# A change to a kernel

A Trainium2 kernel in Tile for eight cores. Each change is traced through the code before it is run; then its result is given, and at the end why.

## The inputs

From the reference program:

~~~python
kernel_name = 'mk_recurrent_d2_jaxref_r8_56ee85'
~~~

The reference program's inputs, by name, type and shape, before any split over the cores:

~~~text
L0_attn_x: bfloat16 [4, 1024, 128]
L0_attn_Wq: bfloat16 [128, 128]
L0_attn_Wk: bfloat16 [128, 128]
L0_attn_Wv: bfloat16 [128, 128]
L0_attn_Wproj: bfloat16 [128, 128]
L0_attn_lq1: bfloat16 [8]
L0_attn_lk1: bfloat16 [8]
L0_attn_lq2: bfloat16 [8]
L0_attn_lk2: bfloat16 [8]
L0_ffn_w_gate: bfloat16 [352, 128]
L0_ffn_w_up: bfloat16 [352, 128]
L0_ffn_w_down: bfloat16 [128, 352]
L1_attn_Wq: bfloat16 [128, 128]
L1_attn_Wk: bfloat16 [128, 128]
L1_attn_Wv: bfloat16 [128, 128]
L1_attn_Wo: bfloat16 [128, 128]
L1_attn_norm_const: bfloat16 [1, 16, 1, 1]
L1_ffn_wg: bfloat16 [8, 128]
L1_ffn_w1: bfloat16 [8, 256, 128]
L1_ffn_w3: bfloat16 [8, 256, 128]
L1_ffn_w2: bfloat16 [8, 128, 256]
~~~

## The kernel

This version passes the check below. Parts that the changes do not touch are left out, as marked.

~~~python
import math
import numpy as np
import ml_dtypes
import concourse.bass as bass
from concourse import mybir
ACT = mybir.ActivationFunctionType
ALU = mybir.AluOpType
AX = mybir.AxisListType
F32 = mybir.dt.float32
F16 = mybir.dt.float16
BF = mybir.dt.bfloat16
I32 = mybir.dt.int32
LAMBDA_INIT = 0.8 - 0.6 * math.exp(-0.3 * 4)
RMS_EPS = float(np.finfo(np.float32).eps)
# ... lines 15 to 17 left out
def input_shard_spec():
    return {
        "L0_attn_x": (("core_a", "core_b"), None, None),
        "L0_ffn_w_gate": (ALL, None),
        "L0_ffn_w_up": (ALL, None),
        "L0_ffn_w_down": (ALL, None),
        "L1_ffn_w1": (ALL, None, None),
        "L1_ffn_w3": (ALL, None, None),
        "L1_ffn_w2": (ALL, None, None),
    }
def _tables():
    inv_freq = 1.0 / 10000.0 ** (np.arange(0, 8, 2, dtype=np.float32) / 8)
    fr = np.outer(np.arange(1024, dtype=np.float32), inv_freq)
    cos, sin = np.cos(fr), np.sin(fr)
    dyn = np.zeros((2, 128, 12 * 128 + 128 + 64), np.float16)
    p = np.arange(128)
    for h in range(2):
        own = np.where(p < 64, 2 * p + h, 2 * (p - 64) + 1 - h)
        for j in range(4):
            for s in range(3):
                tok = (2 * j + s) * 128 + own if s < 2 else 2 * (128 * j + p) + h
                b = (3 * j + s) * 64
                dyn[h, :, b : b + 64] = np.tile(np.repeat(cos[tok], 4, axis=1), (1, 4))
                dyn[h, :, 768 + b : 832 + b] = np.tile(np.repeat(sin[tok], 4, axis=1), (1, 4))
        dyn[h, own, 1536 + p] = 1.0
        q = 2 * np.arange(64) + h
        dyn[h, :, 1664:1728] = np.where(own[:, None] <= q[None, :], 0.0, -30000.0)
    return dyn
def kernel(tc, ins, outs):
    nc = tc.nc
    V, S, T, P = nc.vector, nc.scalar, nc.tensor, nc.gpsimd
    I = ins
    out = outs[0]
    dyn_d = nc.inline_tensor(_tables(), name="dyn_tab")
    stat = np.zeros((128, 128 + 4 + 128), np.float32)
    stat[:, :128] = np.eye(128)
    pp_ = np.arange(128)
    for i in range(4):
# ... lines 56 to 63 stand in the diff
        wk = es.enter_context(tc.sbuf_pool(name="work", bufs=2))
# ... lines 65 to 71 stand in the diff
        def wt(shape, dt, name, bufs=None):
            return wk.tile(shape, dt, name=name, tag=name, **({"bufs": bufs} if bufs else {}))
# ... lines 74 to 79 stand in the diff
            if op1 is None:
                E.tensor_scalar(out=out, in0=a, scalar1=s1, scalar2=None, op0=op0)
            else:
                E.tensor_scalar(out=out, in0=a, scalar1=s1, scalar2=s2, op0=op0, op1=op1)
        def stt(out, a, s, b, op0, op1, acc=None):
            V.scalar_tensor_tensor(out=out, in0=a, scalar=s, in1=b, op0=op0, op1=op1, accum_out=acc)
        def rsqrt(dst, x, n, iters=2, tag="rs"):
            y = wt([128, n], I32, tag + "y")
            a = wt([128, n], F32, tag + "a")
            ts(V, y[:], x.bitcast(I32), 1, ALU.logical_shift_right)
            ts(V, y[:], y[:], -1.0, ALU.mult, RSQRT_MAGIC, ALU.add)
            yf = y[:].bitcast(F32)
            for it in range(iters):
                tt(V, a[:], yf, yf)
                stt(a[:], a[:], -0.5, x, ALU.mult, ALU.mult)
                stt(dst if it == iters - 1 else yf, a[:], 1.5, yf, ALU.add, ALU.mult)
        x = I["L0_attn_x"]
# ... lines 97 to 155 stand in the diff
                V.bn_stats(out=st[:, k, :], in_=src(k))
            v2 = wt([128, n], F32, tag + "v", 1)
            if n <= 3:
                ag = wt([128, n, 2], F32, tag + "ag", 1)
                for k in range(n):
                    V.bn_aggr(out=ag[:, k, :], in_=st[:, k, :])
                V.tensor_copy(out=mu, in_=ag[:, :, 0])
                ts(V, v2[:], ag[:, :, 1], 1e-5, ALU.add)
            else:
                me, mo = st[:, :, 1], st[:, :, 4]
                d = wt([128, n], F32, tag + "d", 1)
                tt(V, mu, me, mo, ALU.add)
                ts(V, mu, mu, 0.5, ALU.mult)
                tt(V, d[:], me, mo, ALU.subtract)
                tt(V, v2[:], st[:, :, 2], st[:, :, 5], ALU.add)
                tt(V, d[:], d[:], d[:])
                ts(V, v2[:], v2[:], 1.0 / 128, ALU.mult, 1e-5, ALU.add)
                stt(v2[:], d[:], 0.25, v2[:], ALU.mult, ALU.add)
            rsqrt(rstd, v2[:], n, 2, tag + "r")
        xn = ct([128, 8, 128], F16, "xn")
        mu = ct([128, 8], F32, "mu")
        rs = ct([128, 8], F32, "rs")
        def ln_keys(lo, hi):
            layernorm_stats(lambda k: xk[:, lo + k, :], hi - lo, mu[:, lo:hi], rs[:, lo:hi], f"ln{lo}")
            for k in range(lo, hi):
# ... lines 181 to 208 stand in the diff
        vp = ct([128, 8, 8, 17], F16, "vp")
        P.memset(vp[:], 1.0)
        def chunk(j):
            t = pm([128, 2, 128], F16)
# ... lines 213 to 226 stand in the diff
            sq = wt([128, 3, 128], F32, "sq")
            S.copy(qk[:], qk_ps[:])
            S.activation(sq[:], qk_ps[:], ACT.Square)
            S.copy(vp[:, 2 * j : 2 * j + 2, :, 0:16], v_ps[:].rearrange("p k (h e) -> p k h e", e=16))
            yield
            ss = wt([128, 3, 16], F32, "ss")
            V.tensor_reduce(out=ss[:], in_=sq[:].rearrange("p s (g d i) -> p (s g) i d", d=8, i=4), axis=AX.X, op=ALU.add)
            ts(V, ss[:], ss[:], 0.125, ALU.mult, RMS_EPS, ALU.add)
            rih = wt([128, 12, 4], F16, "rih")
            rsqrt(rih[:].rearrange("p a b -> p (a b)"), ss[:].rearrange("p s h -> p (s h)"), 48, 2, "rq")
            yield
            qg = qk[:].rearrange("p s (g d i) -> p (s g) d i", d=8, i=4)
            tt(V, qg, qg, rih[:].unsqueeze(2).to_broadcast([128, 12, 8, 4]))
            cosb = dyn[:, 192 * j : 192 * j + 192].rearrange("p (a c) -> p a c", c=16)
            sinb = dyn[:, 768 + 192 * j : 960 + 192 * j].rearrange("p (a c) -> p a c", c=16)
            qv = qk[:].rearrange("p s (g t c) -> p (s g) t c", t=2, c=16)
            ra = wt([128, 12, 2, 16], F16, "ra")
            rb = wt([128, 12, 2, 16], F16, "rb")
            tt(V, ra[:], qv, cosb.unsqueeze(2).to_broadcast([128, 12, 2, 16]))
            tt(V, rb[:, :, 0, :], qv[:, :, 1, :], sinb)
            tt(V, rb[:, :, 1, :], qv[:, :, 0, :], sinb)
            y = wt([128, 12, 2, 16], F16, "yr")
            tt(V, y[:, :, 0, :], ra[:, :, 0, :], rb[:, :, 0, :], ALU.add)
            tt(V, y[:, :, 1, :], ra[:, :, 1, :], rb[:, :, 1, :], ALU.subtract)
# ... lines 251 to 257 stand in the diff
        def attention(j):
            o = psO.tile([128, 272], F32, name=f"o{j}", tag="o")
            for kb in range(2 * j + 2):
                half = kb == 2 * j + 1
                w = 64 if half else 128
                pt = pts.tile([128, 16, 128], F16, name=f"pt{j}_{kb}", tag="pt")
                for hf in range(2):
                    s = psS.tile([128, 2, 512], F32, name=f"s{j}_{kb}_{hf}", tag="s")
                    for gg in range(2):
                        g = 2 * hf + gg
                        T.matmul(s[:, gg, 0 : 4 * w], lhsT=kT[32 * g : 32 * g + 32, kb, :],
# ... lines 269 to 275 stand in the diff
                for sh in range(16):
                    T.matmul(o[128 - w : 128, 17 * sh : 17 * sh + 17], lhsT=pt[:, sh, 0:w], rhs=vp[:, kb, sh // 2, :],
                             start=kb == 0 and sh == 0, stop=kb == 2 * j + 1 and sh == 15, skip_group_check=True)
                yield
            o3 = o[:].rearrange("p (s e) -> p s e", e=17)
            rl = wt([128, 16], F32, "rl")
            V.reciprocal(rl[:], o3[:, :, 16])
            tt(V, rl[:], rl[:], lamv[:].rearrange("p a b -> p (a b)"))
# ... lines 284 to 307 stand in the diff
        rsq = ct([128, 4], F32, "rsq")
        xnq = ct([128, 4, 128], F32, "xnq")
        xqq = ct([128, 4, 128], F32, "xqq")
        def ffn_in():
            layernorm_stats(lambda k: xq[:, k, :], 4, muq[:], rsq[:], "lq")
            yield
            for j in range(4):
# ... lines 315 to 346 stand in the diff
            yield
        x1 = ct([128, 4, 128], F32, "x1")
        def finish0(j):
            E = V if j == 3 else P
            on = onorm[j]
            od = wt([128, 8, 16], F32, "od")
            ov = on[:].rearrange("p (a b) e -> p a b e", b=2)
            tt(E, od[:], ov[:, :, 0, :], ov[:, :, 1, :], ALU.add)
            sq = wt([128, 8, 16], F32, "osq")
            tt(E, sq[:], od[:], od[:])
            yield
            var = wt([128, 8], F32, "ovar")
            V.tensor_reduce(out=var[:], in_=sq[:], axis=AX.X, op=ALU.add)
            ts(V, var[:], var[:], 1.0 / 16, ALU.mult, 1e-5, ALU.add)
            rv = wt([128, 8], F32, "orv")
            rsqrt(rv[:], var[:], 8, 2, "ro")
            yield
# ... lines 364 to 370 stand in the diff
            sp = pm([128, 128], F32)
            T.matmul(sp[:], lhsT=oT[:], rhs=wprT[:], start=True, stop=True)
            sg = wt([128, 128], F32, "sg")
            stt(sg[:], sp[:], 0.25 * (1.0 - LAMBDA_INIT), g4[:, j, :], ALU.mult, ALU.mult)
            tt(E, x1[:, j, :], sg[:], xq[:, j, :], ALU.add)
            yield
        qnT = ct([128, 4, 128], F16, "qnT")
# ... lines 378 to 386 stand in the diff
            layernorm_stats(lambda k: x1[:, j, :], 1, mu1[:], rs1[:], "l1")
            xn1 = wt([128, 128], F16, "xn1")
# ... lines 389 to 395 stand in the diff
            lg = pm([128, 8], F32)
            T.matmul(lg[:], lhsT=xT, rhs=wgT[:], start=True, stop=True)
            l = wt([128, 8], F32, "lg")
            V.tensor_copy(out=l[:], in_=lg[:])
            m8 = wt([128, 8], F32, "m8")
            V.max(out=m8[:], in_=l[:])
            df = wt([128, 1], F32, "df")
            tt(V, df[:], m8[:, 0:1], m8[:, 1:2], ALU.subtract)
            th = wt([128, 1], F32, "thr")
            S.activation(th[:], df[:], ACT.Tanh, scale=0.5)
            wa = wt([128, 2], F32, "wa")
# ... lines 407 to 418 stand in the diff
            sq = wt([128, 2, 128], F32, "sq1")
            S.activation(sq[:], qkv[:, 0:2, :], ACT.Square)
            S.copy(v1[:, j, :], qkv[:, 2, :])
            ss = wt([128, 2, 16], F32, "ss1")
            V.tensor_reduce(out=ss[:], in_=sq[:].rearrange("p s (h d) -> p s h d", d=8), axis=AX.X, op=ALU.add)
            ts(V, ss[:], ss[:], 1e-24, ALU.max)
            ri = wt([128, 32], F32, "ri1")
            rsqrt(ri[:], ss[:].rearrange("p s h -> p (s h)"), 32, 2, "r1")
            yield
# ... lines 428 to 532 stand in the diff
        def gather(dst, src, pattern):
            with tc.collective(replica_groups=RG, shared_outs=[dst], sems=1) as cc:
                (recv,) = cc.sems
# ... lines 536 to 558 stand in the diff
                    pass
        def mix(main, fillers, per=1):
            f = (s_ for g in fillers for s_ in g)
            for _ in main:
                for _ in range(per):
                    next(f, None)
# ... lines 565 to 596 stand in the diff
        kpair = kev[:, bass.ds(b2, 2), :]
        tt(V, kvs[:], kpair[:, 0, :], kpair[:, 1, :], ALU.add)
        mp = pm([128, 128], F32)
        T.matmul(mp[:], lhsT=kvs[:], rhs=woTs[:], start=True, stop=True)
        M = ct([128, 128], F16, "M")
        V.tensor_copy(out=M[:], in_=mp[:])
        for hh in range(2):
            sp = pm([128, 2, 128], F32)
            for k in range(2):
                T.matmul(sp[:, k, :], lhsT=qnT[:, 2 * hh + k, :], rhs=M[:], start=True, stop=True)
            fo = ct([128, 2, 128], F32, f"fo{hh}")
            tt(V, fo[:], sp[:], gg1[:, 2 * hh : 2 * hh + 2, :])
            ob = ct([128, 2, 128], BF, f"ob{hh}")
# ... lines 610 to 617 stand in the diff
~~~

## The check

Each version is built for the chip and then run in the instruction-level simulator with its race detector on. The run must end, and the outputs must be finite and agree with the reference within bounds. A version can fail by a data race, a semaphore race, a deadlock, NaN or inf, wrong values, a read of memory that it has not written, or a refusal by the build. The simulator fills memory that was never written with NaN and refuses most reads of bytes that still belong to an earlier tile. Tile gives a tile its slot at its first write; tiles of one tag take their slots in the order in which the code first writes them, while other ready work may be reordered; a deadlock over slots is found when the kernel is built.

## Change 1, to the kernel above

~~~diff
--- before.py
+++ after.py
@@ -56,8 +56,8 @@
         stat[:, 128 + i] = (pp_ % 4 == i)
     stat[:, 132:260] = (pp_[:, None] // 8 == pp_[None, :] // 8)
     stat_d = nc.inline_tensor(stat, name="stat_tab")
-    idb_d = nc.inline_tensor(np.eye(128).astype(ml_dtypes.bfloat16), name="idb_tab")
-    idh_d = nc.inline_tensor(np.eye(128).astype(np.float16), name="idh_tab")
+    eyes = np.concatenate([np.eye(128).astype(ml_dtypes.bfloat16).view(np.float16), np.eye(128).astype(np.float16)], axis=1)
+    eyes_d = nc.inline_tensor(eyes, name="eye_tab")
     import contextlib
     with contextlib.ExitStack() as es:
         cp = es.enter_context(tc.sbuf_pool(name="const", bufs=1))
@@ -65,7 +65,8 @@
         pts = es.enter_context(tc.sbuf_pool(name="pts", bufs=3))
         psS = es.enter_context(tc.psum_pool(name="psS", bufs=2))
         psO = es.enter_context(tc.psum_pool(name="psO", bufs=1))
-        psM = es.enter_context(tc.psum_pool(name="psM", bufs=3))
+        psM = es.enter_context(tc.psum_pool(name="psM", bufs=2))
+        psF = es.enter_context(tc.psum_pool(name="psF", bufs=1))
         cnt = [0]
         def ct(shape, dt, name):
             return cp.tile(shape, dt, name=name)
@@ -74,6 +75,9 @@
         def pm(shape, dt):
             cnt[0] += 1
             return psM.tile(shape, dt, name=f"pm{cnt[0]}", tag="pm")
+        def pf(shape, dt):
+            cnt[0] += 1
+            return psF.tile(shape, dt, name=f"pf{cnt[0]}", tag="pf")
         def tt(E, out, a, b, op=ALU.mult):
             E.tensor_tensor(out=out, in0=a, in1=b, op=op)
         def ts(E, out, a, s1, op0, s2=None, op1=None):
@@ -97,59 +101,61 @@
         xk = ct([128, 8, 128], BF, "xk")
         xv = x[0].rearrange("(k p) c -> p k c", p=128)
         nc.sync.dma_start(out=xk[:, 0:2], in_=xv[:, 0:2])
-        nc.sync.dma_start(out=xk[:, 2:8], in_=xv[:, 2:8])
-        idb = ct([128, 128], BF, "idb")
-        nc.scalar.dma_start(out=idb[:], in_=idb_d[:, :])
+        eyes_t = ct([128, 256], F16, "eyes")
+        nc.scalar.dma_start(out=eyes_t[:], in_=eyes_d[:, :])
+        idb = eyes_t[:, 0:128].bitcast(BF)
+        idh = eyes_t[:, 128:256]
         wraw = {}
-        for n in ("Wq", "Wk", "Wv", "Wproj"):
-            t = ct([128, 128], BF, "raw_" + n)
-            nc.scalar.dma_start(out=t[:], in_=I["L0_attn_" + n][:, :])
-            wraw[n] = t
+        def load(E, key, src, shape=(128, 128)):
+            t = ct(list(shape), BF, "raw_" + key)
+            E.dma_start(out=t[:], in_=src)
+            wraw[key] = t
+        for n in ("Wv", "Wk", "Wq"):
+            load(nc.scalar, n, I["L0_attn_" + n][:, :])
+        warm = ct([128, 1], F32, "warm")
+        V.memset(warm[:], 0.0)
+        S.activation(warm[:], warm[:], ACT.Exp)
         hS = nc.sync.snap(nc.sync.partition_id() & 1)
         dyn = ct([128, 1728], F16, "dyn")
         dv = dyn_d[bass.ds(hS, 1)].rearrange("o p f -> (o p) f")
         nc.sync.dma_start(out=dyn[:, 1536:], in_=dv[:, 1536:])
+        nc.sync.dma_start(out=xk[:, 2:8], in_=xv[:, 2:8])
         nc.sync.dma_start(out=dyn[:, :1536], in_=dv[:, :1536])
-        idh = ct([128, 128], F16, "idh")
-        nc.scalar.dma_start(out=idh[:], in_=idh_d[:, :])
         stt_t = ct([128, 260], F32, "stat")
-        nc.scalar.dma_start(out=stt_t[:], in_=stat_d[:, :])
+        nc.sync.dma_start(out=stt_t[:], in_=stat_d[:, :])
         idf = stt_t[:, 0:128]
         mask4 = stt_t[:, 128:132]
         bdm = stt_t[:, 132:260]
         perm = dyn[:, 1536:1664]
         mbias = dyn[:, 1664:1728]
+        fw = ct([128, 176], BF, "fw")
+        P.memset(fw[:], 0.0)
+        nc.sync.dma_start(out=fw[0:44, 0:128], in_=I["L0_ffn_w_gate"][:, :])
+        nc.sync.dma_start(out=fw[44:88, 0:128], in_=I["L0_ffn_w_up"][:, :])
+        nc.sync.dma_start(out=fw[88:120, :], in_=I["L0_ffn_w_down"].rearrange("r (f c) -> (r f) c", f=2))
         xq = ct([128, 4, 128], BF, "xq")
         nc.sync.dma_start(
             out=xq[:],
             in_=x[0].rearrange("(j p two) c -> two p j c", two=2, p=128)[bass.ds(hS, 1)].rearrange("o p j c -> (o p) j c"),
         )
+        load(nc.sync, "Wproj", I["L0_attn_Wproj"][:, :])
         lamb = ct([128, 4, 8], BF, "lamb")
         for i, n in enumerate(("lq1", "lk1", "lq2", "lk2")):
             P.dma_start(out=lamb[:, i, :], in_=I["L0_attn_" + n][:].partition_broadcast(128))
+        m1 = ct([128, 2, 128], BF, "m1")
+        m3 = ct([128, 2, 128], BF, "m3")
+        m2 = ct([128, 256], BF, "m2")
+        nc.sync.dma_start(out=m1[:], in_=I["L1_ffn_w1"][0].rearrange("(c p) h -> p c h", p=128))
+        nc.sync.dma_start(out=m3[:], in_=I["L1_ffn_w3"][0].rearrange("(c p) h -> p c h", p=128))
+        nc.sync.dma_start(out=m2[:], in_=I["L1_ffn_w2"][0])
         for n in ("Wq", "Wk", "Wv", "Wo"):
-            t = ct([128, 128], BF, "raw1_" + n)
-            nc.scalar.dma_start(out=t[:], in_=I["L1_attn_" + n][:, :])
-            wraw["1" + n] = t
-        wgr = ct([8, 128], BF, "wgr")
-        nc.scalar.dma_start(out=wgr[:], in_=I["L1_ffn_wg"][:, :])
+            load(nc.sync, "1" + n, I["L1_attn_" + n][:, :])
+        load(nc.sync, "wg", I["L1_ffn_wg"][:, :], (8, 128))
         ncst = ct([128, 1], BF, "ncst")
         nc.sync.dma_start(
             out=ncst[:],
             in_=I["L1_attn_norm_const"].rearrange("a h b c -> h (a b c)").unsqueeze(1).to_broadcast([16, 8, 1]),
         )
-        m1 = ct([128, 2, 128], BF, "m1")
-        m3 = ct([128, 2, 128], BF, "m3")
-        m2 = ct([128, 256], BF, "m2")
-        P.dma_start(out=m1[:], in_=I["L1_ffn_w1"][0].rearrange("(c p) h -> p c h", p=128))
-        P.dma_start(out=m3[:], in_=I["L1_ffn_w3"][0].rearrange("(c p) h -> p c h", p=128))
-        P.dma_start(out=m2[:], in_=I["L1_ffn_w2"][0])
-        WB = 19
-        fw = ct([128, 304], BF, "fw")
-        P.memset(fw[:], 0.0)
-        P.dma_start(out=fw[0:44, 0:128], in_=I["L0_ffn_w_gate"][:, :])
-        P.dma_start(out=fw[64:108, 0:128], in_=I["L0_ffn_w_up"][:, :])
-        P.dma_start(out=fw[0:32, 128:304], in_=I["L0_ffn_w_down"].rearrange("r (f c) -> (r f) c", f=2))
         def layernorm_stats(src, n, mu, rstd, tag):
             st = wt([128, n, 6], F32, tag + "st", 1)
             for k in range(n):
@@ -181,28 +187,34 @@
                 ts(V, xn[:, k, :], xk[:, k, :], mu[:, k : k + 1], ALU.subtract, rs[:, k : k + 1], ALU.mult)
         ln_keys(0, 2)
         wqkvT = ct([128, 3, 128], F16, "wqkvT")
-        tp = pm([128, 4, 128], BF)
-        for i, n in enumerate(("Wq", "Wk", "Wv", "Wproj")):
-            T.transpose(tp[:, i, :], wraw[n][:], idb[:])
+        tv = pm([128, 128], BF)
+        T.transpose(tv[:], wraw["Wv"][:], idb)
+        tp = pm([128, 2, 128], BF)
+        for i, n in enumerate(("Wq", "Wk")):
+            T.transpose(tp[:, i, :], wraw[n][:], idb)
         for i in range(2):
             S.copy(wqkvT[:, i, :].rearrange("p (g d i) -> p g i d", d=8, i=4), tp[:, i, :].rearrange("p (g i d) -> p g i d", d=8, i=4))
+        wm = wt([128, 8], F32, "wm")
+        V.tensor_reduce(out=wm[:], in_=tv[:].rearrange("p (h e) -> p h e", e=16), axis=AX.X, op=ALU.add)
+        ts(V, wm[:], wm[:], 1.0 / 16, ALU.mult)
+        tt(V, wqkvT[:, 2, :].rearrange("p (h e) -> p h e", e=16), tv[:].rearrange("p (h e) -> p h e", e=16),
+           wm[:].unsqueeze(2).to_broadcast([128, 8, 16]), ALU.subtract)
+        lamv = ct([128, 8, 2], F32, "lamv")
         wprT = ct([128, 128], BF, "wprT")
-        S.copy(wprT[:], tp[:, 3, :])
-        wm = wt([128, 8], F32, "wm")
-        V.tensor_reduce(out=wm[:], in_=tp[:, 2, :].rearrange("p (h e) -> p h e", e=16), axis=AX.X, op=ALU.add)
-        ts(V, wm[:], wm[:], 1.0 / 16, ALU.mult)
-        tt(V, wqkvT[:, 2, :].rearrange("p (h e) -> p h e", e=16), tp[:, 2, :].rearrange("p (h e) -> p h e", e=16),
-           wm[:].unsqueeze(2).to_broadcast([128, 8, 16]), ALU.subtract)
-        lp = wt([128, 2, 8], F32, "lp")
-        tt(V, lp[:], lamb[:].rearrange("p (a b) e -> p a b e", b=2)[:, :, 0, :], lamb[:].rearrange("p (a b) e -> p a b e", b=2)[:, :, 1, :])
-        ls = wt([128, 2], F32, "ls")
-        V.tensor_reduce(out=ls[:], in_=lp[:], axis=AX.X, op=ALU.add)
-        S.activation(ls[:], ls[:], ACT.Exp)
-        lamv = ct([128, 8, 2], F32, "lamv")
-        V.memset(lamv[:], 1.0)
-        tt(V, ls[:, 0:1], ls[:, 1:2], ls[:, 0:1], ALU.subtract)
-        ts(V, ls[:, 0:1], ls[:, 0:1], -LAMBDA_INIT, ALU.add)
-        ts(V, lamv[:, :, 1], lamv[:, :, 1], ls[:, 0:1], ALU.mult)
+        def prep_l0():
+            lp = wt([128, 2, 8], F32, "lp")
+            tt(V, lp[:], lamb[:].rearrange("p (a b) e -> p a b e", b=2)[:, :, 0, :], lamb[:].rearrange("p (a b) e -> p a b e", b=2)[:, :, 1, :])
+            ls = wt([128, 2], F32, "ls")
+            V.tensor_reduce(out=ls[:], in_=lp[:], axis=AX.X, op=ALU.add)
+            S.activation(ls[:], ls[:], ACT.Exp)
+            V.memset(lamv[:], 1.0)
+            tt(V, ls[:, 0:1], ls[:, 1:2], ls[:, 0:1], ALU.subtract)
+            ts(V, ls[:, 0:1], ls[:, 0:1], -LAMBDA_INIT, ALU.add)
+            ts(V, lamv[:, :, 1], lamv[:, :, 1], ls[:, 0:1], ALU.mult)
+            t = pf([128, 128], BF)
+            T.transpose(t[:], wraw["Wproj"][:], idb)
+            S.copy(wprT[:], t[:])
+            yield
         xnT = ct([128, 8, 128], F16, "xnT")
         kT = ct([128, 8, 128], F16, "kT")
         qm = ct([128, 4, 4, 128], F16, "qm")
@@ -213,14 +225,13 @@
             for k in range(2):
                 T.transpose(t[:, k, :], xn[:, 2 * j + k, :], perm)
             S.copy(xnT[:, 2 * j : 2 * j + 2, :], t[:])
-            xqT = wt([128, 2, 64], F16, "xoT")
-            S.copy(xqT[:], t[:, :, 0:64])
             yield
             qk_ps = pm([128, 3, 128], F32)
             v_ps = pm([128, 2, 128], F32)
             for k in range(2):
                 T.matmul(qk_ps[:, k, :], lhsT=xnT[:, 2 * j + k, :], rhs=wqkvT[:, 1, :], start=True, stop=True)
-            T.matmul(qk_ps[:, 2, :], lhsT=xqT[:].rearrange("p a b -> p (a b)"), rhs=wqkvT[:, 0, :], start=True, stop=True)
+            for k in range(2):
+                T.matmul(qk_ps[64 * k : 64 * k + 64, 2, :], lhsT=xnT[:, 2 * j + k, 0:64], rhs=wqkvT[:, 0, :], start=True, stop=True)
             for k in range(2):
                 T.matmul(v_ps[:, k, :], lhsT=xnT[:, 2 * j + k, :], rhs=wqkvT[:, 2, :], start=True, stop=True)
             qk = wt([128, 3, 128], F16, "qk")
@@ -251,7 +262,7 @@
             yield
             t2 = pm([128, 3, 128], F16)
             for s in range(3):
-                T.transpose(t2[:, s, :], y[:, 4 * s : 4 * s + 4].rearrange("p g t c -> p (g t c)"), idh[:])
+                T.transpose(t2[:, s, :], y[:, 4 * s : 4 * s + 4].rearrange("p g t c -> p (g t c)"), idh)
             V.tensor_copy(out=kT[:, 2 * j : 2 * j + 2, :], in_=t2[:, 0:2, :])
             tt(V, qm[:, j], t2[:, 2, :].unsqueeze(1).to_broadcast([128, 4, 128]), mask4.unsqueeze(2).to_broadcast([128, 4, 128]))
         onorm = {}
@@ -269,7 +280,7 @@
                                  rhs=qm[32 * g : 32 * g + 32, j, :, 128 - w : 128], start=True, stop=kb < 2 * j)
                     if kb >= 2 * j:
                         for gg in range(2):
-                            T.matmul(s[:, gg, 0 : 4 * w].rearrange("p (i c) -> p i c", i=4)[:, :, 0:64], lhsT=idh[:],
+                            T.matmul(s[:, gg, 0 : 4 * w].rearrange("p (i c) -> p i c", i=4)[:, :, 0:64], lhsT=idh,
                                      rhs=mbias.unsqueeze(1).to_broadcast([128, 4, 64]), start=False, stop=True)
                     S.activation(pt[:, 8 * hf : 8 * hf + 8, 0:w].rearrange("p (g i) c -> p g i c", g=2),
                                  s[:, :, 0 : 4 * w].rearrange("p g (i c) -> p g i c", i=4), ACT.Exp, scale=1.0 / math.sqrt(8.0))
@@ -284,24 +295,29 @@
             on = wt([128, 16, 16], F32, "on")
             tt(V, on[:], o3[:, :, 0:16], rl[:].unsqueeze(2).to_broadcast([128, 16, 16]))
             onorm[j] = on
-        def quant(xin, n, dst, floor, tag):
+        def quant(xin, n, dst, floor, tag, shrink=None, E=None):
             nb = n // 16
             mx = wt([128, nb], F32, tag + "mx")
             V.tensor_reduce(out=mx[:], in_=xin.rearrange("p (b e) -> p b e", e=16), axis=AX.X, op=ALU.max, apply_absolute_value=True)
             ts(V, mx[:], mx[:], 1.0 / 6.0, ALU.mult, floor, ALU.max)
+            E = E or P
             rc = wt([128, nb], F32, tag + "rc")
-            V.reciprocal(rc[:], mx[:])
+            if shrink:
+                ts(V, rc[:], mx[:], shrink, ALU.mult)
+                V.reciprocal(rc[:], rc[:])
+            else:
+                V.reciprocal(rc[:], mx[:])
             v = wt([128, n], F32, tag + "v")
             c = wt([128, n], F32, tag + "c")
             b3 = lambda a: a.rearrange("p (b e) -> p b e", e=16)
             bc = lambda a: a.unsqueeze(2).to_broadcast([128, nb, 16])
-            tt(P, b3(v[:]), b3(xin), bc(rc[:]))
+            tt(E, b3(v[:]), b3(xin), bc(rc[:]))
             yield
             ts(V, c[:].bitcast(I32), v[:].bitcast(I32), 0x7F800000, ALU.bitwise_and)
             ts(V, c[:], c[:], 1.0, ALU.max, GRID_MAGIC, ALU.mult)
-            tt(P, v[:], v[:], c[:], ALU.add)
-            tt(P, v[:], v[:], c[:], ALU.subtract)
-            tt(P, b3(dst), b3(v[:]), bc(mx[:]))
+            tt(E, v[:], v[:], c[:], ALU.add)
+            tt(E, v[:], v[:], c[:], ALU.subtract)
+            tt(E, b3(dst), b3(v[:]), bc(mx[:]))
             yield
         g4 = ct([128, 4, 128], F32, "g4")
         muq = ct([128, 4], F32, "muq")
@@ -315,32 +331,36 @@
                 ts(P, xnq[:, j, :], xq[:, j, :], muq[:, j : j + 1], ALU.subtract, rsq[:, j : j + 1], ALU.mult)
             yield from quant(xnq[:].rearrange("p j c -> p (j c)"), 512, xqq[:].rearrange("p j c -> p (j c)"), 1e-12, "qx")
         def ffn(j):
-            tx = pm([128, 128], F32)
+            tx = pf([128, 128], F32)
             T.transpose(tx[:], xqq[:, j, :], idf)
             xqT = wt([128, 128], F32, "xqT")
             S.copy(xqT[:], tx[:])
             yield
-            gp = pm([128, 352], F32)
-            up = pm([128, 352], F32)
-            T.matmul(gp[:], lhsT=xqT[:], rhs=fev[:, :, 0:44], start=True, stop=True)
-            T.matmul(up[:], lhsT=xqT[:], rhs=fev[:, :, 44:88], start=True, stop=True)
             th = wt([128, 352], F32, "th")
-            S.activation(th[:], gp[:], ACT.Tanh, scale=0.5)
-            stt(th[:], th[:], 1.0, gp[:], ALU.add, ALU.mult)
-            tt(V, th[:], th[:], up[:])
-            yield
+            for a in range(2):
+                gu = pf([128, 2, 176], F32)
+                for w in range(2):
+                    T.matmul(gu[:, w, :], lhsT=xqT[:], rhs=fev[:, 4 * a : 4 * a + 4, 44 * w : 44 * w + 44], start=True, stop=True)
+                ta = th[:, 176 * a : 176 * a + 176]
+                S.activation(ta, gu[:, 0, :], ACT.Tanh, scale=0.5)
+                stt(ta, ta, 1.0, gu[:, 0, :], ALU.add, ALU.mult)
+                tt(V, ta, ta, gu[:, 1, :])
+                yield
             hq = wt([128, 352], F32, "hq")
             yield from quant(th[:], 352, hq[:], 2e-12, "qh")
-            ht = pm([128, 4, 128], F32)
-            for q in range(4):
-                T.transpose(ht[0:88, q, :], hq[:, 88 * q : 88 * q + 88], idf)
+            ht = pf([128, 4, 128], F32)
+            parts = [(n, c0, f) for f in range(2) for n, c0 in ((128, 0), (48, 128))]
+            for q, (n, c0, f) in enumerate(parts):
+                T.transpose(ht[0:n, q, :], hq[:, 176 * f + c0 : 176 * f + c0 + n], idf)
             hT = wt([128, 4, 128], F32, "hT")
-            S.copy(hT[0:88], ht[0:88])
-            yield
-            yp = pm([128, 128], F32)
-            for q in range(4):
-                rhs = fev[0:88, :, 88 + 32 * (q % 2) : 120 + 32 * (q % 2)].rearrange("p r (w f) -> p r w f", f=2)[:, :, :, q // 2]
-                T.matmul(yp[:], lhsT=hT[0:88, q, :], rhs=rhs, start=q == 0, stop=q == 3)
+            for n, k in ((128, 0), (48, 1)):
+                S.copy(hT[0:n].rearrange("p (f k) c -> p f k c", k=2)[:, :, k], ht[0:n].rearrange("p (f k) c -> p f k c", k=2)[:, :, k])
+            yield
+            yp = pf([128, 128], F32)
+            for q, (n, c0, f) in enumerate(parts):
+                o0 = 88 if c0 == 0 else 120
+                rhs = fev[0:n, :, o0 : o0 + 32].rearrange("p r (w f) -> p r w f", f=2)[:, :, :, f]
+                T.matmul(yp[:], lhsT=hT[0:n, q, :], rhs=rhs, start=q == 0, stop=q == 3)
             ty = wt([128, 128], F32, "ty")
             S.activation(ty[:], yp[:], ACT.Tanh, scale=0.25)
             stt(g4[:, j, :], ty[:], 1.0, yp[:], ALU.add, ALU.mult)
@@ -364,7 +384,7 @@
             oh = wt([128, 8, 16], F16, "oh")
             tt(E, oh[:], od[:], rv[:].unsqueeze(2).to_broadcast([128, 8, 16]))
             tp = pm([128, 128], F16)
-            T.transpose(tp[:], oh[:].rearrange("p a e -> p (a e)"), idh[:])
+            T.transpose(tp[:], oh[:].rearrange("p a e -> p (a e)"), idh)
             oT = wt([128, 128], F16, "oT")
             S.copy(oT[:], tp[:])
             yield
@@ -378,9 +398,10 @@
         kn = ct([128, 4, 2, 128], F16, "kn")
         v1 = ct([128, 4, 128], F16, "v1")
         xT1 = ct([128, 512], F16, "xT1")
-        xw = ct([128, 8, 512], F16, "xw")
-        wdr = nc.dram_tensor("wdr", [512, 8], F16)
-        wbc = ct([128, 4, 128, 8], F16, "wbc")
+        xw = ct([128, 8, 384], F16, "xw")
+        wdr = nc.dram_tensor("wdr", [384, 8], F16)
+        wbc = ct([128, 3, 128, 8], F16, "wbc")
+        ews = {}
         def layer1(j):
             mu1 = wt([128, 1], F32, "mu1")
             rs1 = wt([128, 1], F32, "rs1")
@@ -389,7 +410,7 @@
             ts(V if j == 3 else P, xn1[:], x1[:, j, :], mu1[:], ALU.subtract, rs1[:], ALU.mult)
             yield
             tp = pm([128, 128], F16)
-            T.transpose(tp[:], xn1[:], idh[:])
+            T.transpose(tp[:], xn1[:], idh)
             xT = xT1[:, 128 * j : 128 * j + 128]
             S.copy(xT, tp[:])
             yield
@@ -407,12 +428,14 @@
             ts(V, wa[:, 0:1], th[:], 0.5, ALU.mult, 0.5, ALU.add)
             ts(V, wa[:, 1:2], th[:], -0.5, ALU.mult, 0.5, ALU.add)
             e1 = wt([128, 8], F32, "e1")
-            ew = wt([128, 8], F16, "ew")
+            ew = wt([128, 8], F32 if j == 3 else F16, f"ew{j == 3}")
+            ews[j] = ew
             ts(V, e1[:], l[:], m8[:, 0:1], ALU.is_equal, wa[:, 0:1], ALU.mult)
             ts(V, l[:], l[:], m8[:, 1:2], ALU.is_equal, wa[:, 1:2], ALU.mult)
             tt(V, ew[:], e1[:], l[:], ALU.add)
-            nc.sync.dma_start(out=wdr[128 * j : 128 * j + 128, :], in_=ew[:])
-            nc.sync.dma_start(out=wbc[:, j], in_=wdr[128 * j : 128 * j + 128, :].partition_broadcast(128))
+            if j < 3:
+                nc.sync.dma_start(out=wdr[128 * j : 128 * j + 128, :], in_=ew[:])
+                nc.sync.dma_start(out=wbc[:, j], in_=wdr[128 * j : 128 * j + 128, :].partition_broadcast(128))
             yield
             qkv = pm([128, 3, 128], F32)
             T.matmul(qkv[:], lhsT=xT, rhs=w1T[:, 0:384].rearrange("p (a b) -> p a b", a=3), start=True, stop=True)
@@ -428,105 +451,73 @@
             tt(V, kn[:, j].rearrange("p s (h d) -> p (s h) d", d=8), qkv[:, 0:2, :].rearrange("p s (h d) -> p (s h) d", d=8),
                ri[:].unsqueeze(2).to_broadcast([128, 32, 8]))
             tq = pm([128, 128], F16)
-            T.transpose(tq[:], kn[:, j, 0, :], idh[:])
+            T.transpose(tq[:], kn[:, j, 0, :], idh)
             S.copy(qnT[:, j, :], tq[:])
             yield
-            tt(P, xw[:, :, 128 * j : 128 * j + 128], xT.unsqueeze(1).to_broadcast([128, 8, 128]), wbc[:, j].rearrange("p t e -> p e t"))
-            yield
-        def moe(lo, hi, y):
-            n = 128 * (hi - lo)
-            c0 = 128 * lo
+            if j < 3:
+                tt(P, xw[:, :, 128 * j : 128 * j + 128], xT.unsqueeze(1).to_broadcast([128, 8, 128]), wbc[:, j].rearrange("p t e -> p e t"))
+            yield
+        def moe3(y):
+            n = 384
             for e in range(8):
                 for cc in range(2):
-                    h1 = pm([128, n], F32)
-                    h3 = pm([128, n], F32)
-                    T.matmul(h1[:], lhsT=mev[:, e, 128 * cc : 128 * cc + 128], rhs=xT1[:, c0 : c0 + n], start=True, stop=True)
-                    T.matmul(h3[:], lhsT=mev[:, e, 256 + 128 * cc : 384 + 128 * cc], rhs=xw[:, e, c0 : c0 + n], start=True, stop=True)
-                    sl = wt([128, n], BF, f"sl{n}")
-                    S.activation(sl[:], h1[:], ACT.Silu)
-                    a = wt([128, n], BF, f"a{n}")
-                    tt(V, a[:], sl[:], h3[:])
-                    for k in range(hi - lo):
-                        first = e == 0 and cc == 0 and k == 0
-                        last = e == 7 and cc == 1 and k == hi - lo - 1
+                    h = psS.tile([128, 2, 512], F32, name=f"h{e}_{cc}", tag="s")
+                    T.matmul(h[:, 0, 0:n], lhsT=mev[:, e, 128 * cc : 128 * cc + 128], rhs=xT1[:, 0:n], start=True, stop=True)
+                    T.matmul(h[:, 1, 0:n], lhsT=mev[:, e, 256 + 128 * cc : 384 + 128 * cc], rhs=xw[:, e, 0:n], start=True, stop=True)
+                    sl = wt([128, n], BF, "sl", 3)
+                    S.activation(sl[:], h[:, 0, 0:n], ACT.Silu)
+                    a = wt([128, n], BF, "a", 3)
+                    tt(V, a[:], sl[:], h[:, 1, 0:n])
+                    for k in range(3):
                         T.matmul(y[:, 128 * k : 128 * k + 128], lhsT=a[:, 128 * k : 128 * k + 128],
-                                 rhs=mev[:, e, 512 + 128 * cc : 640 + 128 * cc], start=first, stop=last, skip_group_check=True)
+                                 rhs=mev[:, e, 512 + 128 * cc : 640 + 128 * cc],
+                                 start=e == 0 and cc == 0 and k == 0, stop=e == 7 and cc == 1 and k == 2, skip_group_check=True)
                     yield
+        def moe1(ew, acc):
+            for ep in range(4):
+                h = psS.tile([128, 2, 512], F32, name=f"h3_{ep}", tag="s")
+                y = pf([128, 2, 128], F32) if ep % 2 else psO.tile([128, 2, 128], F32, name=f"y3_{ep}", tag="o")
+                for q in range(4):
+                    e, cc = 2 * ep + q // 2, q % 2
+                    T.matmul(h[:, 0, 128 * q : 128 * q + 128], lhsT=mev[:, e, 128 * cc : 128 * cc + 128], rhs=xT1[:, 384:512], start=True, stop=True)
+                    T.matmul(h[:, 1, 128 * q : 128 * q + 128], lhsT=mev[:, e, 256 + 128 * cc : 384 + 128 * cc], rhs=xT1[:, 384:512], start=True, stop=True)
+                sl = wt([128, 512], BF, "sl3")
+                S.activation(sl[:], h[:, 0, :], ACT.Silu)
+                a = wt([128, 512], BF, "a3")
+                tt(V, a[:], sl[:], h[:, 1, :])
+                for q in range(4):
+                    e, cc = 2 * ep + q // 2, q % 2
+                    T.matmul(y[:, q // 2, :], lhsT=a[:, 128 * q : 128 * q + 128], rhs=mev[:, e, 512 + 128 * cc : 640 + 128 * cc],
+                             start=cc == 0, stop=cc == 1)
+                for k in range(2):
+                    e = 2 * ep + k
+                    if e == 0:
+                        ts(V, acc, y[:, k, :], ew[:, e : e + 1], ALU.mult)
+                    else:
+                        stt(acc, y[:, k, :], ew[:, e : e + 1], acc, ALU.mult, ALU.add)
+                yield
+        fmine = ct([128, 152], F32, "fmine")
+        mmine = ct([128, 768], BF, "mmine")
         def prep_ffn_weights():
-            nb = WB
-            b3 = lambda a: a.rearrange("p (b e) -> p b e", e=16)
-            bc = lambda a: a.unsqueeze(2).to_broadcast([128, nb, 16])
-            w = ct([128, 304], F32, "fwf")
-            P.tensor_copy(out=w[:], in_=fw[:])
-            wa = ct([128, 304], F32, "fwa")
-            ts(V, wa[:].bitcast(I32), w[:].bitcast(I32), 0x7FFFFFFF, ALU.bitwise_and)
-            mx = ct([128, nb], F32, "fmx")
-            V.tensor_reduce(out=mx[:], in_=b3(wa[:]), axis=AX.X, op=ALU.max)
-            s = ct([128, nb], F32, "fs")
-            d = ct([128, nb], F32, "fd")
-            ts(P, s[:], mx[:], 1.0 / 6.0, ALU.mult)
-            ts(P, d[:], s[:], 4.0, ALU.mult)
-            tt(P, d[:], mx[:], d[:], ALU.subtract)
-            s2 = ct([128, nb], F32, "fs2")
-            ts(P, s2[:], s[:], 2.0, ALU.mult)
-            tt(P, d[:], d[:], s2[:], ALU.subtract)
-            ts(P, d[:], d[:], 1.0 / 6.0, ALU.mult)
-            tt(P, s[:], s[:], d[:], ALU.add)
-            ts(P, s[:], s[:], 1e-12, ALU.max)
-            rc = ct([128, nb], F32, "frc")
-            V.reciprocal(rc[:], s[:])
-            sh = ct([128, nb], F32, "fsh")
-            sl = ct([128, nb], F32, "fsl")
-            ts(V, sh[:].bitcast(I32), s[:].bitcast(I32), 0xFFFFF000 - 2**32, ALU.bitwise_and)
-            tt(P, sl[:], s[:], sh[:], ALU.subtract)
-            q = ct([128, 304], F32, "fq")
-            qh = ct([128, 304], F32, "fqh")
-            ql = ct([128, 304], F32, "fql")
-            r = ct([128, 304], F32, "fr")
-            t = ct([128, 304], F32, "ft")
-            tt(P, b3(q[:]), b3(wa[:]), bc(rc[:]))
-            ts(V, qh[:].bitcast(I32), q[:].bitcast(I32), 0xFFFFF000 - 2**32, ALU.bitwise_and)
-            tt(P, ql[:], q[:], qh[:], ALU.subtract)
-            tt(P, b3(t[:]), b3(qh[:]), bc(sh[:]))
-            tt(P, r[:], wa[:], t[:], ALU.subtract)
-            for a_, b_ in ((qh, sl), (ql, sh), (ql, sl)):
-                tt(P, b3(t[:]), b3(a_[:]), bc(b_[:]))
-                tt(P, r[:], r[:], t[:], ALU.subtract)
-            tt(P, b3(r[:]), b3(r[:]), bc(rc[:]))
-            tt(P, q[:], q[:], r[:], ALU.add)
-            ts(V, r[:], q[:], 0.25, ALU.is_gt)
-            for m in (0.75, 1.25, 1.75):
-                stt(r[:], q[:], m, r[:], ALU.is_gt, ALU.add)
-            ts(V, t[:], q[:], 5.0, ALU.is_gt, 2.0, ALU.mult)
-            for m in (2.5, 3.5):
-                stt(t[:], q[:], m, t[:], ALU.is_gt, ALU.add)
-            stt(r[:], t[:], 2.0, r[:], ALU.mult, ALU.add)
-            ts(V, t[:].bitcast(I32), w[:].bitcast(I32), -(2**31), ALU.bitwise_and)
-            ts(P, r[:], r[:], 0.5, ALU.mult)
-            tt(P, b3(r[:]), b3(r[:]), bc(s[:]))
-            wq = ct([128, 304], F32, "fwq")
-            tt(V, wq[:].bitcast(I32), r[:].bitcast(I32), t[:].bitcast(I32), ALU.bitwise_or)
-            mine = ct([128, 152], F32, "fmine")
-            P.memset(mine[:], 0.0)
-            tp = pm([128, 108 + 64], F32)
-            T.transpose(tp[:, 0:108], wq[0:108, 0:128], idf[0:108, 0:108])
-            for q2 in range(2):
-                T.transpose(tp[0:88, 108 + 32 * q2 : 140 + 32 * q2], wq[0:32, 128 + 88 * q2 : 216 + 88 * q2], idf[0:32, 0:32])
-            V.tensor_copy(out=mine[:, 0:44], in_=tp[:, 0:44])
-            V.tensor_copy(out=mine[:, 44:88], in_=tp[:, 64:108])
-            V.tensor_copy(out=mine[0:88, 88:152], in_=tp[0:88, 108:172])
-            return mine
+            wq = ct([128, 176], F32, "fwq")
+            yield from quant(fw[:], 176, wq[:], 1e-12, "qw", shrink=1.0 + 2.0**-16, E=V)
+            tp = pf([128, 2, 128], F32)
+            P.memset(fmine[:], 0.0)
+            T.transpose(tp[:, 0, 0:120], wq[0:120, 0:128], idf[0:120, 0:120])
+            T.transpose(tp[0:48, 1, 0:120], wq[0:120, 128:176], idf[0:120, 0:120])
+            V.tensor_copy(out=fmine[:, 0:120], in_=tp[:, 0, 0:120])
+            V.tensor_copy(out=fmine[0:48, 120:152], in_=tp[0:48, 1, 88:120])
+            gather(fev[:], fmine[:], "R p f -> S p R f")
+            yield
         def prep_moe_weights():
-            mine = ct([128, 768], BF, "mmine")
+            src = [m1[:, 0, :], m1[:, 1, :], m3[:, 0, :], m3[:, 1, :], m2[:, 0:128], m2[:, 128:256]]
             for blk in range(2):
-                t = pm([128, 3, 128], BF)
+                t = pf([128, 3, 128], BF)
                 for i in range(3):
-                    n = 3 * blk + i
-                    src = (m1[:, n, :], m3[:, n - 2, :], m2[:, 128 * (n - 4) : 128 * (n - 4) + 128])[n // 2] if False else (
-                        m1[:, n, :] if n < 2 else m3[:, n - 2, :] if n < 4 else m2[:, 128 * (n - 4) : 128 * (n - 3)])
-                    T.transpose(t[:, i, :], src, idb[:])
-                S.copy(mine[:, 384 * blk : 384 * blk + 384].rearrange("p (a b) -> p a b", a=3), t[:])
-            return mine
+                    T.transpose(t[:, i, :], src[3 * blk + i], idb)
+                S.copy(mmine[:, 384 * blk : 384 * blk + 384].rearrange("p (a b) -> p a b", a=3), t[:])
+            gather(mev[:], mmine[:], "R p f -> S p R f")
+            yield
         RG = [list(range(8))]
         fev = ct([128, 8, 152], F32, "fev")
         mev = ct([128, 8, 768], BF, "mev")
@@ -536,23 +527,23 @@
                 n = cc.remote_dma_broadcast_einops(dst, src, remote_sem=recv, repeat=pattern)
                 cc.wait_inc(recv, 16, acquire=[dst])
         w1T = ct([128, 384], BF, "w1T")
-        woT = ct([128, 128], BF, "woT")
+        woTs = ct([128, 128], F16, "woTs")
         wgT = ct([128, 8], BF, "wgT")
         vsc = ct([128, 1], F32, "vsc")
         def prep_l1():
-            t = pm([128, 4, 128], BF)
+            t = pf([128, 4, 128], BF)
             for i, n in enumerate(("1Wq", "1Wk", "1Wv", "1Wo")):
-                T.transpose(t[:, i, :], wraw[n][:], idb[:])
+                T.transpose(t[:, i, :], wraw[n][:], idb)
             S.copy(w1T[:].rearrange("p (a b) -> p a b", a=3), t[:, 0:3, :])
-            t2 = pm([128, 8], BF)
-            T.transpose(t2[:], wgr[:], idb[0:8, 0:8])
-            S.copy(wgT[:], t2[:])
             S.activation(vsc[:], ncst[:], ACT.Tanh, scale=0.5)
             ts(V, vsc[:], vsc[:], 1.0, ALU.add, -0.5 * math.log(1024.0), ALU.mult)
             S.activation(vsc[:], vsc[:], ACT.Exp)
-            woTs = ct([128, 128], F16, "woTs")
             ts(V, woTs[:], t[:, 3, :], vsc[:], ALU.mult)
-            return woTs
+            yield
+            t2 = pf([128, 8], BF)
+            T.transpose(t2[:], wraw["wg"][:], idb[0:8, 0:8])
+            S.copy(wgT[:], t2[:])
+            yield
         def run(*gens):
             for g in gens:
                 for _ in g:
@@ -565,32 +556,29 @@
             for _ in f:
                 pass
         run(chunk(0))
-        ln_keys(2, 8)
-        fm = prep_ffn_weights()
-        gather(fev[:], fm[:], "R p f -> S p R f")
-        mm_ = prep_moe_weights()
-        gather(mev[:], mm_[:], "R p f -> S p R f")
-        mix(attention(0), [chunk(1)], 2)
-        woTs = prep_l1()
-        mix(attention(1), [chunk(2), ffn_in()], 2)
-        mix(attention(2), [chunk(3), ffn(0), ffn(1), finish0(0)], 3)
-        mix(attention(3), [finish0(1), layer1(0), ffn(2), layer1(1), finish0(2), ffn(3), layer1(2)], 5)
-        ya = psS.tile([128, 384], F32, name="ya", tag="s")
-        yb = psS.tile([128, 128], F32, name="yb", tag="s")
+        ln_keys(2, 4)
+        mix(attention(0), [chunk(1), prep_ffn_weights()], 2)
+        ln_keys(4, 8)
+        mix(attention(1), [chunk(2), ffn_in(), prep_moe_weights(), prep_l0(), prep_l1()], 3)
+        mix(attention(2), [chunk(3), ffn(0), finish0(0), ffn(1), layer1(0)], 4)
+        mix(attention(3), [finish0(1), layer1(1), ffn(2), finish0(2), layer1(2), ffn(3)], 4)
+        kvm = ct([128, 128], F16, "kvm")
+        kev = ct([128, 8, 128], F16, "kev")
         def last():
             yield from finish0(3)
             yield from layer1(3)
-        mix(last(), [moe(0, 3, ya)], 1)
-        kvp = pm([128, 128], F32)
-        for j in range(4):
-            T.matmul(kvp[:], lhsT=v1[:, j, :], rhs=kn[:, j, 1, :], start=j == 0, stop=j == 3)
-        kvm = ct([128, 128], F16, "kvm")
-        tt(V, kvm[:], kvp[:], bdm)
-        kev = ct([128, 8, 128], F16, "kev")
-        gather(kev[:], kvm[:], "R p f -> S p R f")
-        run(moe(3, 4, yb))
+            kvp = pm([128, 128], F32)
+            for j in range(4):
+                T.matmul(kvp[:], lhsT=v1[:, j, :], rhs=kn[:, j, 1, :], start=j == 0, stop=j == 3)
+            tt(V, kvm[:], kvp[:], bdm)
+            gather(kev[:], kvm[:], "R p f -> S p R f")
+            yield
+        ya = psO.tile([128, 384], F32, name="ya", tag="o")
+        yb = ct([128, 128], F32, "yb")
+        mix(last(), [moe3(ya)], 1)
         gg1 = ct([128, 4, 128], F32, "gg1")
         S.activation(gg1[:, 0:3, :], ya[:].rearrange("p (k c) -> p k c", k=3), ACT.Silu)
+        run(moe1(ews[3], yb[:]))
         S.activation(gg1[:, 3, :], yb[:], ACT.Silu)
         b2 = V.snap(V.partition_id() & 6)
         kvs = ct([128, 128], F16, "kvs")
@@ -610,8 +598,7 @@
             tt(V, ob[:], fo[:], x1[:, 2 * hh : 2 * hh + 2, :], ALU.add)
             oe = ct([128, 2, 8, 128], BF, f"oe{hh}")
             gather(oe[:], ob[:], "R p j c -> S p j R c")
-            for b in range(4):
-                for k in range(2):
-                    (nc.sync if (b + k) % 2 else nc.scalar).dma_start(
-                        out=out[b].rearrange("(j p h) c -> p j (h c)", p=128, h=2)[:, 2 * hh + k],
-                        in_=oe[:, k, 2 * b : 2 * b + 2, :].rearrange("p h c -> p (h c)"))
+            for k in range(2):
+                (nc.sync if k else nc.scalar).dma_start(
+                    out=out.rearrange("b (j p h) c -> p j b (h c)", p=128, h=2)[:, 2 * hh + k],
+                    in_=oe[:, k].rearrange("p (b h) c -> p b (h c)", h=2))
~~~

### Trace

1. Hunks in order.
- Two identity tables become one F16 table, `eyes_d`.
- `psM` goes from 3 buffers to 2, and a `psF` pool of 1 with helper `pf` is added.
- Loads are reordered over queues, `fw` becomes [128,176], and a `warm` tile is added.
- Wq/Wk/Wv transposes use new tiles `tv` and `tp`. The Wproj transpose and all `lamv` arithmetic move into a generator, `prep_l0`.
- `chunk` writes the own-query product in two row halves. `idh[:]` becomes `idh`.
- `quant` gains `shrink` and `E`. `ffn` works in two halves of 176 columns through `pf`.
- `layer1` keeps `ews`, and only j < 3 goes through `wdr`/`wbc`/`xw`.
- `moe` splits into `moe3` (tag "s" plus `ya` in tag "o") and `moe1`.
- The weight preparations become generators that gather. `prep_l1` becomes a generator.
- The schedule at the bottom is rewritten, and output DMAs are merged.

2. PSUM space. A "s" tile is [128,2,512] F32 = 4096 B, which is 2 banks; two buffers give 4. `psO` takes 1 ([128,272] F32 = 1088 B; `ya` 1536 B). `psM` takes 2 ([128,3,128] F32 = 1536 B). `psF` takes 1 (largest is [128,4,128] F32 = 2048 B). The total is 8 of 8 banks, so it fits.

3. Identities. `eyes` joins 128 columns of bf16 bits viewed as float16 with 128 float16 columns. `eyes_t[:, 0:128].bitcast(BF)` is bf16 again, and the columns from 128 are F16. Both halves are written by one DMA on `nc.scalar` before the first transpose. The types match at every printed use: `idb` with BF data, `idh` with F16.

4. `chunk`'s query product. For k = 0 the output is partitions 0–63, for k = 1 partitions 64–127, each from a 64-column `lhsT`. Starts 0 and 64 are legal column tiles. Could the second `start=True` spoil the first? The Trainium skill, on PSUM, confines `first_mm` clearing to the bank times the quadrants written, and it clears bits, not data. Each half is one complete matmul, so nothing accumulates afterwards. Harmless.

5. Moved definitions: `wprT`. Its writer is now `S.copy(wprT[:], t[:])` in `prep_l0`, listed in `mix(attention(1), [chunk(2), ffn_in(), prep_moe_weights(), prep_l0(), prep_l1()], 3)`. Its first reader is `finish0(0)`, in the mix of `attention(2)`. `mix` drains with `for _ in f: pass`, so the write is traced earlier.

6. Moved definitions: `lamv`. Where is its first read? In `attention(j)`, after the kb loop: `tt(V, rl[:], rl[:], lamv[:].rearrange("p a b -> p (a b)"))`. It is unconditional, so j = 0 executes it too.

7. The order traced by hand. `run(chunk(0))` and `ln_keys(2, 4)` come first. Then comes `mix(attention(0), [chunk(1), prep_ffn_weights()], 2)`. `attention(0)` has `range(2)`: it yields after kb = 0 and after kb = 1. Two filler steps follow each, four in all, all inside `chunk(1)`. The third `next` of main runs the tail: `V.reciprocal(rl[:], ...)`, then the multiply by `lamv`, then `on` and `onorm[0]`. The remaining fillers drain afterwards. Neither `chunk` nor `prep_ffn_weights` touches `lamv`.

8. Who has written `lamv` by then? At top level only `lamv = ct([128, 8, 2], F32, "lamv")` stands, which reserves the name. The removed top-level `V.memset(lamv[:], 1.0)` and `ts(V, lamv[:, :, 1], ...)` reappear only inside `def prep_l0()`. A Python generator body runs nothing until it is advanced. Its sole call is in the next mix, that of `attention(1)`, after the traced tail of `attention(0)`.

9. Could reordering save it? Dependencies follow the traced order: the read in `attention(0)` precedes the memset, so the pair is a write after a read. That holds the memset behind the read, not before it. Nor is the multiplication discarded: `onorm[0]` feeds `finish0(0)`, then `x1[:, 0, :]`. The read therefore always meets 64 bytes per partition that no instruction has filled. `lamv` is a constant-pool tile with its own name, so no predecessor lends it data either.

10. Remaining schedule, briefly. "on" has two work slots. `onorm[2]` is written in the tail of `attention(2)`, after 6 × 4 = 24 filler steps. `chunk(3)` has 4 visible yields and `ffn(0)` about 7, so `finish0(0)` reads `onorm[0]` near step 12, before the slot is needed again. `finish0(1)` is the first filler of `attention(3)`, which has 8 trips, so `onorm[1]` is also free in time.

11. `psF` with one slot: fillers run one after another, and each `pf` tile's readers are traced before the next `pf` tile is written. In `ffn`, `gu` for a = 0 is finished by `tt(V, ta, ta, gu[:, 1, :])` before a = 1. No cycle there.

12. `moe1`: `y3_0` needs tag "o" while `ya` holds it. `ya`'s last reader, the Silu into `gg1[:, 0:3, :]`, is traced before `run(moe1(...))`. In `y`, q = 2 starts only after the q = 0, 1 group has ended, so clearing the bank's bits loses no partial sum. `acc` is written by `ts` at e = 0 before any `stt` reads it.

13. `ffn`'s down product: q = 2f + k, with 128 then 48 rows. `fmine` holds down rows at columns 88:120, and the 48-row remainder at 120:152. That agrees with `o0`.

14. Weighing: the places in steps 2–5 and 10–13 close. The `lamv` read of steps 6–9 does not, and it is certain on every schedule and every core. The simulator fills unwritten memory with NaN, so NaN would follow in `onorm[0]`, but the uninitialised read itself comes first. The forecast is a failure at the multiply by `lamv` in `attention(0)`, as a read of memory never written.

Verdict before the run: it reads memory that it has not written, or goes out of bounds (chance of passing: 3 in 100).

### Result

The version read memory that it had not written, or went out of bounds.

~~~text
concourse.bass_interp.WorkerFailure: Worker process crashed during simulation: 1 (exit code 1), 2 (exit code 1), 3 (exit code 1), 4 (exit code 1), 5 (exit code 1), 6 (exit code 1), 7 (exit code 1), 8 (exit code 1)
Worker 1 raised RuntimeError: Attempt to read data for sbuf tensor lamv_204 (id: 37) accessed memory that's uninitialized
(The other workers' errors are in this exception's `raised`, and on stderr.)
~~~

## Trying a fix

Steps 6 to 9 found this fault: worker 1 names `lamv_204` (id 37), uninitialized, the tile multiplied in the tail of `attention(0)`. Its writes must be traced before that tail. Making `prep_l0()` the first filler there supplies them and keeps the generator.

~~~diff
--- before.py
+++ after.py
@@ -558,7 +558,7 @@
         run(chunk(0))
         ln_keys(2, 4)
-        mix(attention(0), [chunk(1), prep_ffn_weights()], 2)
+        mix(attention(0), [prep_l0(), chunk(1), prep_ffn_weights()], 2)
         ln_keys(4, 8)
-        mix(attention(1), [chunk(2), ffn_in(), prep_moe_weights(), prep_l0(), prep_l1()], 3)
+        mix(attention(1), [chunk(2), ffn_in(), prep_moe_weights(), prep_l1()], 3)
         mix(attention(2), [chunk(3), ffn(0), finish0(0), ffn(1), layer1(0)], 4)
         mix(attention(3), [finish0(1), layer1(1), ffn(2), finish0(2), layer1(2), ffn(3)], 4)
~~~

The first filler step after kb = 0 now traces all `lamv` writes, before the tail; `lamb` and `raw_Wproj` are already loaded. The one `psF` slot is read by the copy into `wprT` before `prep_ffn_weights` takes it, and `chunk(1)` still drains before `attention(1)`. No space is added. What remains is what the first fault hid: the halved FFN, the `shrink` rounding of weights, and the new expert code, whose printed index arithmetic agrees. Chance of passing: 83 in 100.

The patched version passed the check.

The run confirms that moving the call cures the missing write and keeps the rest of the change; the patched version was not run on a chip. It gives up the placement of `prep_l0()` beside `attention(1)`, and `chunk(1)` gets three rather than four of the filler steps before the tail. The Wproj transpose moves too, although only the `lamv` lines needed it. Running `prep_l0()` after `run(chunk(0))` would also supply the writes.

## Why change 1 failed

The deciding rule has two parts: a Python generator body does nothing until advanced, and Tile's dependencies follow traced order. The first part is the language's; the second means that a write traced after a read can only be held behind it. Before the change, the top-level `lamv` writes stood ahead of every attention. By the code, a chip would multiply by leftover SBUF bytes, and the results would be harmed (not run).

The trace in hindsight. Steps 6 to 8 decided it, and they hold: the unconditional read, the four filler steps spent in `chunk(1)`, and the sole writer called one mix later. Step 9 rightly excluded reordering as a rescue.

The failing run stopped early, so it settles nothing about the values, sums and indices of steps 10 to 13; their slots had passed the build, where a deadlock over slots is found. The patched version leaves the lines of those steps unchanged, so its pass supports them in the simulator only. The counts in step 10, 24 filler steps and 4 + 7 yields before `finish0(0)`, agree with the code. The trace named no second fault, and the patched version showed none.

To carry over. When straight-line setup moves into a generator that a scheduler advances, find the first read of each tile it fills, in every consumer's tail too, and count filler steps to confirm that the write is traced first.
